# A change to a kernel

A Trainium2 kernel in raw Bass. Each change is traced through the code before it is run; then its result is given, and at the end why.

## The inputs

From the reference program:

~~~python
kernel_name = 'mk_flamingo_gated_d4_seqx_r8_41e615'
~~~

The reference program's inputs, by name, type and shape:

~~~text
x: float32 [4, 256, 256]
ctx_1024: float32 [4, 256, 128]
fside_BxSx2_0: float32 [4, 256, 2]
fside_BxS2xS2_0: float32 [4, 256, 256]
g_xattn: float32 [4]
g_ffn: float32 [4]
L0_xattn_in_proj_w: float32 [256, 128]
L0_xattn_conv_w: float32 [256, 4]
L0_xattn_conv_b: float32 [256]
L0_xattn_x_proj_w: float32 [40, 256]
L0_xattn_dt_proj_w: float32 [256, 8]
L0_xattn_dt_proj_b: float32 [256]
L0_xattn_A_log: float32 [256, 16]
L0_xattn_D: float32 [256]
L0_ffn_A: float32 [8, 64, 256]
L0_ffn_B: float32 [8, 256, 64]
L0_ffn_Wr: float32 [8, 256]
L0_ffn_br: float32 [8]
L1_xattn_Wq: float32 [256, 2048]
L1_xattn_Wk: float32 [128, 2048]
L1_xattn_Wv: float32 [128, 2048]
L1_xattn_Wo: float32 [2048, 256]
L1_xattn_gq: float32 [128]
L1_xattn_gk: float32 [128]
L1_ffn_w_gate: float32 [1024, 256]
L1_ffn_w_up: float32 [1024, 256]
L1_ffn_w_down: float32 [256, 1024]
L2_xattn_Wq: float32 [256, 256]
L2_xattn_Wkv: float32 [128, 512]
L2_xattn_Wout: float32 [256, 256]
L2_xattn_bout: float32 [256]
L2_ffn_gate_w: float32 [8, 256]
L2_ffn_w_up: float32 [8, 1024, 256]
L2_ffn_w_down: float32 [8, 256, 512]
L3_ffn_gate_w: float32 [256, 768]
L3_ffn_up_w: float32 [256, 768]
L3_ffn_down_w: float32 [768, 256]
L3_ffn_gate_scale: float32 [768]
L3_ffn_up_scale: float32 [768]
L3_ffn_down_scale: float32 [256]
~~~

## The kernel

This version passes the check below. Parts that the changes do not touch are left out, as marked.

~~~python
from contextlib import ExitStack
import numpy as np
import concourse.bass as bass
from concourse import mybir
ALU = mybir.AluOpType
ACT = mybir.ActivationFunctionType
AX = mybir.AxisListType
F32 = mybir.dt.float32
BF16 = mybir.dt.bfloat16
F16 = mybir.dt.float16
P = 128
NB, SEQ, DM = 4, 256, 256
NT = NB * SEQ // P
NTOK = NB * SEQ
DC = DM // P
CTX = 128
HALF = 512
# ... lines 18 to 25 left out
def await_count(engine, semaphore, value):
    if isinstance(value, int) and value <= 0:
        return
    engine.wait_ge(semaphore, value)
class Core:
    def __init__(self, nc, ctx, dram):
        self.nc, self.dram = nc, dram
        sb = lambda name, shape, dt=F32: ctx.enter_context(nc.sbuf_tensor(name, shape, dt))
        self.X = sb("X", [P, NT, DM])
        self.xn = sb("xn", [P, NT, DM])
        self.xnT = sb("xnT", [P, DC, NTOK])
        self.stats = sb("stats", [P, NT, 6])
        self.meanvar = sb("meanvar", [P, NT, 2])
        self.rstd = sb("rstd", [P, NT])
        self.ident = sb("ident", [P, P])
        self.identh = sb("identh", [P, P], BF16)
        self.ones = sb("ones", [P, P])
        self.eps = sb("eps", [P, 1])
        self.gates = sb("gates", [P, 8])
        self.bank = ctx.enter_context(nc.psum_tensor("bank", [P, 8, HALF], F32))
# ... lines 46 to 83 left out
        self.gs, self.us, self.ds = sb("gs", [P, FP_FF // P]), sb("us", [P, FP_FF // P]), sb("ds", [P, DM])
        self.amax_w = [sb(f"amax_w{r}", [P, c * NB]) for r, c in enumerate((DC, 1))]
    def stage(self, name):
        return Stage(self, name)
# ... lines 88 to 90 left out
class Stage:
    def __init__(self, core, name):
        self.core, self.nc, self.name = core, core.nc, name
# ... lines 94 to 97 left out
        self.stats_done = self.sem("stats_done")
        self.aggr_done = self.sem("aggr_done")
        self.root_done = self.sem("root_done")
        self.rstd_done = self.sem("rstd_done")
        self.xn_ready = self.sem("xn_ready")
        self.turned = self.sem("turned")
        self.xnT_ready = self.sem("xnT_ready")
# ... lines 105 to 110 left out
    def sem(self, name):
        self.semaphores.append(self.nc.alloc_semaphore(name=f"{self.name}_{name}"))
        return self.semaphores[-1]
    def look_ahead(self):
        self.ahead_stats, self.ahead_aggr, self.ahead_root = (self.sem(n) for n in ("ahead_stats", "ahead_aggr", "ahead_root"))
    def ahead_stats_of(self, dve, tiles):
        c = self.core
        for t in tiles:
            dve.bn_stats(c.stats[:, t, :], c.X[:, t, :]).then_inc(self.ahead_stats, 1)
    def ahead_aggr_of(self, dve, tiles):
        c = self.core
        for t in tiles:
            dve.wait_ge(self.ahead_stats, t + 1)
            dve.bn_aggr(c.meanvar[:, t, :], c.stats[:, t, :]).then_inc(self.ahead_aggr, 1)
    def ahead_roots(self, act, halves=range(2)):
        c = self.core
        for h in halves:
            cols = slice(h * NT // 2, (h + 1) * NT // 2)
            act.wait_ge(self.ahead_aggr, (h + 1) * NT // 2)
            act.activation(c.rstd[:, cols], c.meanvar[:, cols, 1], ACT.Sqrt, bias=c.eps[:, 0:1]).then_inc(self.ahead_root, 1)
    def ahead_reciprocal(self, dve, h):
        cols = slice(h * NT // 2, (h + 1) * NT // 2)
        dve.wait_ge(self.ahead_root, h + 1)
        dve.reciprocal(self.core.rstd[:, cols], self.core.rstd[:, cols])
    def normalise_vector(self, dve):
        c = self.core
        for t in range(NT):
            dve.tensor_scalar(c.xn[:, t, :], c.X[:, t, :], c.meanvar[:, t, 0:1], c.rstd[:, t:t + 1],
                              ALU.subtract, ALU.mult).then_inc(self.xn_ready, 1)
    def norm_vector(self, dve, complete=None):
        c = self.core
        halves = [range(h * NT // 2, (h + 1) * NT // 2) for h in range(2)]
        for h, tiles in enumerate(halves):
            if complete is not None:
                complete(h)
            for t in tiles:
                dve.bn_stats(c.stats[:, t, :], c.X[:, t, :]).then_inc(self.stats_done, 1)
            for t in tiles:
                dve.wait_ge(self.stats_done, t + 1)
                dve.bn_aggr(c.meanvar[:, t, :], c.stats[:, t, :]).then_inc(self.aggr_done, 1)
        for h, tiles in enumerate(halves):
            cols = slice(tiles[0], tiles[-1] + 1)
            dve.wait_ge(self.root_done, h + 1)
            dve.reciprocal(c.rstd[:, cols], c.rstd[:, cols]).then_inc(self.rstd_done, 1)
            dve.wait_ge(self.rstd_done, h + 1)
            for t in tiles:
                dve.tensor_scalar(c.xn[:, t, :], c.X[:, t, :], c.meanvar[:, t, 0:1], c.rstd[:, t:t + 1],
                                  ALU.subtract, ALU.mult).then_inc(self.xn_ready, 1)
    def norm_tensor(self, pe):
        c = self.core
        for t in range(NT):
            pe.wait_ge(self.xn_ready, t + 1)
            for k in range(DC):
                last = pe.transpose(c.bank[:, 2 * k + t // 4, (t % 4) * P:(t % 4 + 1) * P],
                                    c.xn[:, t, k * P:(k + 1) * P], c.ident[:, :])
            last.then_inc(self.turned, 1)
    def norm_root_half(self, act, h):
        c = self.core
        cols = slice(h * NT // 2, (h + 1) * NT // 2)
        act.wait_ge(self.aggr_done, (h + 1) * NT // 2)
        act.activation(c.rstd[:, cols], c.meanvar[:, cols, 1], ACT.Sqrt, bias=c.eps[:, 0:1]).then_inc(self.root_done, 1)
# ... lines 172 to 174 left out
    def norm_bring(self, act):
        c = self.core
        for h in range(2):
            act.wait_ge(self.turned, 4 * (h + 1))
            for k in range(DC):
                act.copy(c.xnT[:, k, h * HALF:(h + 1) * HALF], c.bank[:, 2 * k + h, :]).then_inc(self.xnT_ready, 1)
# ... lines 181 to 195 stand in the diff
    CC = 2
    XR = 2 * NS + DR
# ... lines 198 to 203 left out
    with core.stage("ssm") as s:
# ... lines 205 to 236 left out
        S = {n: s.sem(n) for n in names}
        b_in = [s.sem(f"b_in{r}") for r in range(NROW)]
        bank = core.bank
        gate = core.gates[:, 0:1]
        DT_BANK = (0, 6)
        two = lambda a: a.rearrange("p (h n) -> p h n", h=2)
# ... lines 243 to 252 left out
        with nc.Block() as block:
            @block.sync
            def _(sp):
# ... lines 256 to 259 left out
                sp.dma_start(core.ident[:, :], d["ident"]).then_inc(S["ident_s"], 16)
# ... lines 261 to 286 left out
            def _(pe):
                def keep_busy(n, at=7):
                    for _ in range(n):
                        pe.matmul(bank[:, at, 0:DM], core.blank[:, 0:P], core.blank[:, :], start=True, stop=True)
# ... lines 291 to 631 left out
def stage_lora_moe(core):
    nc, d = core.nc, core.dram
    NE, RANK = 8, 64
    ER = NE * RANK
    JC = ER // P
    with core.stage("lora") as s:
        wA, wB, wR, bias, rank8 = core.low_A, core.low_B, core.low_R, core.low_bias, core.low_rank8
# ... lines 639 to 655 left out
        core.vo_in = s.sem("vo_in")
# ... lines 657 to 659 left out
        h_done, masked, hot_ready, hot_turned, chosen_ready, spread_done, mask_ready, weight_ready, out_done, added = (
# ... lines 661 to 675 left out
        bank = core.bank
        lgp = bank[:, 4, 0:2 * P].rearrange("p (h j r) -> p j h r", h=2, j=4)[:, :, :, 0:NE]
        gate = core.gates[:, 4:5]
        with nc.Block() as block:
            @block.sync
            def _(sp):
                for i, n in enumerate(("l1_gate", "l1_up", "l1_down")):
                    sp.dma_start(raw[i][:, :].rearrange("p (c f) -> p c f", c=DC if i < 2 else BIT_FF // P),
                                 d[n].rearrange("(c p) f -> p c f", p=P)).then_inc(raw_in[i], 16)
                sp.dma_start(core.wk_in.rearrange("p (h n) -> p h n", h=16), d["l1x_k"].rearrange("h p n -> p h n")).then_inc(half_in[0], 16)
                sp.dma_start(core.ctxT_in, d["ctxT"]).then_inc(half_in[1], 16)
                sp.dma_start(core.ctx_nat[:, :].rearrange("p (t n) -> p t n", t=NT), d["ctx"].rearrange("(t p) n -> p t n", p=P)
                             ).then_inc(half_in[2], 16)
                sp.dma_start(core.wq_in.rearrange("p (h c n) -> p (h c) n", h=16, c=DC),
                             d["l1x_q"].rearrange("h (c p) n -> p (h c) n", p=P)).then_inc(half_in[3], 16)
                sp.dma_start(core.wvT_in, d["l1x_vT"].rearrange("h p n -> p h n")).then_inc(core.vo_in, 16)
                sp.dma_start(core.wo_in, d["l1x_o"].rearrange("h p n -> p h n")).then_inc(core.vo_in, 16)
# ... lines 693 to 757 left out
            def _(act):
                junk = core.wvo[:, :, :].rearrange("p h n -> p (h n)")
                wk_flat, ctxT_flat = core.wk_half[:, 0, :, :].rearrange("p h n -> p (h n)"), core.ctxT_half[:, 0, :]
                def weigh(src, kind, k):
                    cols = slice(k * NTOK, (k + 1) * NTOK)
# ... lines 763 to 766 left out
                def high(halves, src, kind, k):
                    cols = slice(k * NTOK, (k + 1) * NTOK)
# ... lines 769 to 804 left out
            def _(pool):
                pool.memset(sizes[:, :], 0.0).then_inc(sizes_clear, 1)
                core.clear_past()
            @block.vector
            def _(dve):
# ... lines 810 to 877 left out
                def scaled(i):
# ... lines 879 to 923 left out
def stage_attention_16(core):
    nc, d = core.nc, core.dram
    NH, HD = 16, 128
# ... lines 927 to 930 left out
    with core.stage("a16") as s:
# ... lines 932 to 938 left out
        wq_in, wq = s.sb("wq_in", [P, 2, DC * HD]), s.sb("wq", [P, 2, 2, DC * HD], F16)
# ... lines 940 to 947 left out
        bias = s.sb("bias", [P, 2, 2])
# ... lines 949 to 959 left out
        S = {n: s.sem(n) for n in names}
        s.look_ahead()
        bank = core.bank
        gate = core.gates[:, 1:2]
        RING, PAIRS = 3, NH // 2
# ... lines 965 to 974 left out
        with nc.Block() as block:
            @block.sync
            def _(sp):
                def load_q(h, p):
                    sp.dma_start(wq_in[:, p, :].rearrange("p (c n) -> p c n", c=DC),
                                 d["l1x_q"][bass.ds(h, 1)].rearrange("h (c p) n -> p (h c) n", p=P)).then_inc(wq_loaded[p], 16)
                sp.dma_start(gains[:, :], d["l1x_gains"]).then_inc(in_s, 16)
                for p in range(2):
                    load_q(p, p)
                for m in range(2):
                    with sp.Fori(1 - m, NH // 2) as i:
                        for p in range(2):
                            sp.wait_ge(S["wq_split"], 2 * i + (NH * m + p - 1))
                            load_q(2 * i + p, p)
            @block.tensor
            def _(pe):
# ... lines 991 to 1104 left out
                def mix(n, m, j):
# ... lines 1106 to 1108 left out
                    halves = (p_hi, p_lo)
# ... lines 1110 to 1128 left out
                def keep_busy(n):
                    for _ in range(n):
                        pe.matmul(bank[:, 0, :], wk[:, 0, 0, :], ctxT[:, 0, 0:HALF], start=True, stop=True)
# ... lines 1132 to 1182 left out
            def _(act):
# ... lines 1184 to 1254 left out
                def exps(n, p, j):
# ... lines 1256 to 1260 left out
                    for q in range(2):
                        last = act.activation(prob[:, j, q, :], bank[:, 2 + j, q * SEQ:(q + 1) * SEQ], ACT.Exp,
                                              scale=q_factor[:, p, 2 * j + q:2 * j + q + 1],
                                              bias=bias[:, j, q:q + 1], accum_out=total[:, j, q:q + 1])
                    last.then_inc(S["exp_done"], 1)
                def mix_high(n, j):
                    i = 2 * n + j
                    act.wait_ge(S["mix_done"], i + 1)
                    await_count(act, S["out_done"], 2 * n + (j - 1))
# ... lines 1270 to 1301 left out
                mix_high(2 * NH - 1, 0)
# ... lines 1303 to 1309 stand in the diff
                pool.memset(pick[:, :], 0.0).then_inc(consts, 1)
# ... lines 1311 to 1314 left out
                def query_high(n, p):
                    pool.wait_ge(wq_loaded[p], 8 * n + (16 - 8 * p))
                    await_count(pool, S["q_done"], n - 1)
                    pool.tensor_tensor(wq[:, p, 0, :], wq_in[:, p, :], core.half_scale[:, 2:3].to_broadcast([P, DC * HD]), ALU.mult
# ... lines 1319 to 1321 left out
                def key_square(n):
                    cols = slice(n % 2 * HALF, (n % 2 + 1) * HALF)
                    pool.wait_ge(S["k_brought"], n + 1)
                    await_count(pool, S["k_sums"], n // 4 - 1)
                    pool.tensor_tensor(k_sq[:, n // 4 % 2, n // 2 % 2, cols], keys[:, n // 2, cols], keys[:, n // 2, cols], ALU.mult
# ... lines 1327 to 1354 left out
            def _(dve):
# ... lines 1356 to 1374 left out
                def xn_low(i):
                    h, c = i // DC, i % DC
                    dve.wait_ge(S["xn_hi"], i + 1)
                    cols = slice(h * HALF, (h + 1) * HALF)
# ... lines 1379 to 1451 left out
                def invert(n, j):
# ... lines 1453 to 1455 left out
                    dve.reciprocal(inverse[:, j, :], total[:, j, :]).then_inc(S["inv_ready"], 1)
# ... lines 1457 to 1462 left out
                def mix_low(n, j):
                    i = 2 * n + j
                    dve.wait_ge(S["mix_hi_ready"], i + 1)
                    await_count(dve, S["out_done"], 2 * n + (j - 1))
                    dve.scalar_tensor_tensor(mix_half[:, 1, j, :], bank[:, 5, 0:SEQ], 1.0 / P_SCALE, mix_half[:, 0, j, :],
                                             ALU.mult, ALU.subtract).then_inc(S["mix_ready"], 1)
                def add(m, j):
                    dve.wait_ge(S["vo_step"], 9)
                    dve.wait_ge(S["out_done"], 2 * NH * (m + 1) - 1 + j)
# ... lines 1472 to 1475 left out
                    last.then_inc(S["added"], 1)
# ... lines 1477 to 1523 left out
                dve.wait_ge(S["added"], 2)
                s.ahead_stats_of(dve, range(NT // 2))
                bring(2 * NH - 1, 1)
                s.ahead_aggr_of(dve, range(NT // 2))
# ... lines 1528 to 1534 stand in the diff
    FC = FF // P
# ... lines 1536 to 1538 left out
    with core.stage("bit") as s:
        tern, wback = core.tern, core.wback
        w_gate, w_up = (tern[i][:, :].rearrange("p (c f) -> p c f", c=DC) for i in range(2))
        w_down = tern[2][:, :].rearrange("p (c f) -> p c f", c=FC)
# ... lines 1543 to 1546 left out
        xqT = s.sb("xqT", [P, DC, NTOK], BF16)
# ... lines 1548 to 1552 left out
        amax2, qscale2, back2 = (s.sb(n, [P, NT]) for n in ("amax2", "qscale2", "back2"))
        out_scale = s.sb("out_scale", [P, 1])
        fq = s.sb("fq", [P, 2, FF], BF16)
        fqT = s.sb("fqT", [P, 2, FC, P], BF16)
# ... lines 1557 to 1559 left out
        gate_up, silu_done, inter_ready, inter_turned, interT_ready = (s.sem(n) for n in (
            "gate_up", "silu_done", "inter_ready", "inter_turned", "interT_ready"))
        negated = s.sem("negated")
        up_done, h_copied = s.sem("up_done"), s.sem("h_copied")
        h_done, h_read, fq_ready, fq_turned, fqT_ready, out_done, added = (s.sem(n) for n in (
            "h_done", "h_read", "fq_ready", "fq_turned", "fqT_ready", "out_done", "added"))
        s.look_ahead()
        bank = core.bank
# ... lines 1568 to 1573 stand in the diff
                for k in range(2):
                    sp.dma_start(hadamard[:, k, :], d["hadamard"]).then_inc(consts, 16)
            @block.tensor
            def _(pe):
# ... lines 1578 to 1584 left out
                def gate_and_up(n):
                    t, h = n // 2, n % 2
                    pe.wait_ge(xqT_ready, t + 1)
                    await_count(pe, silu_done, n)
                    await_count(pe, up_done, n)
# ... lines 1590 to 1593 left out
                    last.then_inc(gate_up, 1)
# ... lines 1595 to 1612 left out
                def turn_fq(t):
                    pe.wait_ge(fq_ready, t + 1)
                    if t >= 1:
                        pe.wait_ge(fqT_ready, t)
                    for j in range(FC):
                        last = pe.transpose(half_bf(5)[:, j * P:(j + 1) * P], fq[:, t % 2, j * P:(j + 1) * P],
                                            core.identh[:, :])
# ... lines 1620 to 1628 stand in the diff
                turn_xq(1)
                gate_and_up(0)
# ... lines 1631 to 1634 left out
                for n in range(2 * NT):
# ... lines 1636 to 1638 left out
                    if n % 2 == 0 and n >= 6:
                        down(n // 2 - 3)
                    transform(n)
                    if n in (2, 3):
                        turn_xq(2 * n)
# ... lines 1644 to 1658 stand in the diff
                    act.copy(xqT[:, :, t * P:(t + 1) * P], half_bf(XQ_BANK[t % 2])[:, 0:DC * P].rearrange("p (c n) -> p c n", c=DC)
                             ).then_inc(xqT_ready, 1)
                def silu_of(n):
                    act.wait_ge(gate_up, n + 1)
                    if n >= 2:
                        act.wait_ge(inter_ready, n - 1)
                    act.activation(silu[:, n % 2, :], bank[:, 0, :], ACT.Silu, scale=gback[:, n // 2:n // 2 + 1]
                                   ).then_inc(silu_done, 1)
                    act.activation(up[:, n % 2, :], bank[:, 1, :], ACT.Copy, scale=uback[:, n // 2:n // 2 + 1]
                                   ).then_inc(up_done, 1)
# ... lines 1669 to 1677 left out
                def bring_fq(t):
                    act.wait_ge(fq_turned, t + 1)
                    if t >= 2:
                        act.wait_ge(out_done, t - 1)
                    act.copy(fqT[:, t % 2, :, :], half_bf(5)).then_inc(fqT_ready, 1)
# ... lines 1683 to 1690 left out
                for n in range(2 * NT):
# ... lines 1692 to 1697 left out
                        bring_xq(2 * n)
                        bring_xq(2 * n + 1)
# ... lines 1700 to 1707 stand in the diff
                core.clear_past()
                pool.wait_ge(consts, 2 * 16)
                pool.tensor_scalar(hadamard[:, 2, :], hadamard[:, 1, :], -1.0, None, ALU.mult).then_inc(negated, 1)
                def inter_of(n):
                    pool.wait_ge(silu_done, n + 1)
                    pool.wait_ge(up_done, n + 1)
                    await_count(pool, inter_turned, n - 1)
                    pool.tensor_tensor(inter[:, n % 2, :], up[:, n % 2, :], silu[:, n % 2, :], ALU.mult).then_inc(inter_ready, 1)
                for n in range(2 * NT):
                    inter_of(n)
            @block.vector
            def _(dve):
                steps = [0]
                def chain(ins):
                    steps[0] += 1
# ... lines 1723 to 1740 stand in the diff
                    dve.wait_ge(s.xn_ready, tiles[-1] + 1)
                    chain(dve.tensor_reduce(amax[:, cols], core.xn[:, cols, :], AX.X, ALU.max, apply_absolute_value=True))
                    chain(dve.tensor_scalar(amax[:, cols], amax[:, cols], EPS, None, ALU.max))
                    chain(dve.reciprocal(qscale[:, cols], amax[:, cols]))
                    chain(dve.tensor_scalar(qscale[:, cols], qscale[:, cols], QMAX, None, ALU.mult))
                    for t in tiles[0::2]:
# ... lines 1747 to 1749 left out
                        if t == tiles[0]:
                            chain(dve.reciprocal(back[:, cols], qscale[:, cols]))
# ... lines 1752 to 1754 left out
                                              ).then_inc(xq_ready, 1)
                        if t == tiles[0]:
# ... lines 1757 to 1763 stand in the diff
                def butterflies(t):
                    dve.wait_ge(h_done, 2 * t + 2)
                    f0, f1 = fly[:, 0, :], fly[:, 1, :]
                    pair = lambda a, m: a.rearrange("p (a two b) -> p a two b", two=2, b=m * P)
# ... lines 1768 to 1774 left out
                    col = slice(t, t + 1)
                    chain(dve.tensor_reduce(amax2[:, col], f1, AX.X, ALU.max, apply_absolute_value=True))
                    chain(dve.tensor_scalar(amax2[:, col], amax2[:, col], 1.0 / 128, EPS / 4, ALU.mult, ALU.max))
                    chain(dve.reciprocal(qscale2[:, col], amax2[:, col]))
                    chain(dve.tensor_scalar(f0, f1, qscale2[:, col], ROUND, ALU.mult, ALU.add))
                    if t >= 2:
                        dve.wait_ge(fq_turned, t - 1)
                    dve.tensor_scalar(fq[:, t % 2, :], f0, ROUND, QMAX - 1, ALU.subtract, ALU.min).then_inc(fq_ready, 1)
# ... lines 1783 to 1789 stand in the diff
                    s.ahead_stats_of(dve, range(t, t + 1))
                for t in range(NT):
# ... lines 1792 to 1797 left out
                s.ahead_aggr_of(dve, range(NT // 2))
# ... lines 1799 to 1801 left out
                s.ahead_aggr_of(dve, range(NT // 2, NT))
                for h in range(2):
                    s.ahead_reciprocal(dve, h)
def stage_attention_32(core):
    nc, d = core.nc, core.dram
    NH, HD = 32, 8
# ... lines 1808 to 1825 left out
    with core.stage("a32") as s:
        s.look_ahead()
        wq, wkv, wout = core.turn_q, core.turn_kv, s.sb("wout", [P, DC, DM])
# ... lines 1829 to 1850 left out
        S = {n: s.sem(n) for n in names}
        placed = [s.sem(f"placed{k}") for k in range(NSH)]
        bank = core.bank
# ... lines 1854 to 1861 left out
        with nc.Block() as block:
            @block.sync
            def _(sp):
                sp.dma_start(ctxT[:, :], d["ctxT"]).then_inc(S["ctx_in"], 16)
                sp.dma_start(wout[:, :, :], d["l2x_out"].rearrange("(c p) n -> p c n", p=P)).then_inc(S["w_in"], 16)
                sp.dma_start(bout[:, :], d["l2x_bout"].partition_broadcast(P)).then_inc(S["w_in"], 16)
                for n in range(NBLOCK):
                    b, u = n // (NQ // 2), 2 * (n % (NQ // 2))
                    sp.wait_ge(S["shift_ready"], n + 1)
                    for k in range(2):
                        sp.dma_start(q_stack[SHIFT:P:ROWS, u + k, b * SEQ:(b + 1) * SEQ],
                                     shift[QUAD * k:QUAD * (k + 1), n % NSH, :]).then_inc(placed[n % NSH], 16)
                    if 2 <= n < 2 + EARLY:
                        load_expert(sp, core, n - 2).then_inc(S["experts_in"], 16)
                    elif 2 + EARLY <= n < 2 + 2 * EARLY:
                        load_expert_back(sp, core, n - 2 - EARLY).then_inc(S["experts_in"], 16)
# ... lines 1878 to 1887 stand in the diff
                        pe.matmul(bank[:, t % 3, 0:DM], core.xnT[:, c, t * P:(t + 1) * P], wq[:, c, :],
# ... lines 1889 to 1894 stand in the diff
                def turn(t):
# ... lines 1896 to 1906 left out
                def keep_busy(n, into):
                    for _ in range(n):
                        pe.matmul(bank[:, into, :], k_stack[:, 0, 0:P], k_stack[:, 0, 0:HALF], start=True, stop=True)
# ... lines 1910 to 2037 left out
                for t in range(NT):
# ... lines 2039 to 2041 left out
                    if t >= 2:
                        pe.wait_ge(S["added"], t - 1)
                    for c in range(DC):
                        last = pe.matmul(bank[:, 2 + t % 2, 0:DM], attnT[:, t % 2, c, :], wout[:, c, :], start=c == 0, stop=c == DC - 1)
                    last.then_inc(S["out_done"], 1)
            @block.scalar
            def _(act):
                act.copy(ident16[:, :], core.ident[:, :]).then_inc(S["ident16_ready"], 1)
# ... lines 2050 to 2108 left out
                act.preload_act_table_set("sqrt_and_others")
                bring_quad(NSTEP - 2)
                bring_quad(NSTEP - 1)
                for t in range(NT):
                    act.wait_ge(S["attn_turned"], t + 1)
                    if t >= 2:
                        act.wait_ge(S["out_done"], t - 1)
                    act.copy(attnT[:, t % 2, :, :], bank[:, t % 2, 0:DM].rearrange("p (c n) -> p c n", c=DC)
                             ).then_inc(S["attnT_ready"], 1)
# ... lines 2118 to 2123 stand in the diff
                pool.memset(slots[:, :, 1, :, SHIFT:SHIFT + 1], SHIFT_ONE).then_inc(S["slots_clear"], 1)
                pool.memset(values[:, :, :, HD:VW], 1.0).then_inc(S["values_one"], 1)
# ... lines 2126 to 2144 left out
                pool.wait_ge(s.xn_ready, NT)
                pool.tensor_scalar(bout[:, :], bout[:, :], gate, None, ALU.mult).then_inc(S["bias_added"], 1)
                pool.wait_ge(S["bias_added"], 1)
                pool.tensor_tensor(core.X[:, :, :], core.X[:, :, :], bout[:, :].unsqueeze(1).to_broadcast([P, NT, DM]), ALU.add
# ... lines 2149 to 2156 stand in the diff
                def rotate(t):
                    if t >= 2:
# ... lines 2159 to 2161 left out
                    for e in range(2):
                        last = dve.tensor_tensor(at(crossed[:, t % 2, :], e), at(bank[:, t % 3, :], 1 - e),
                                                 wide(sin8[:, t, :, :].rearrange("p k (n two) -> p k n two", two=2)[:, :, :, e]), ALU.mult)
# ... lines 2165 to 2184 left out
                def normalise(f):
# ... lines 2186 to 2188 left out
                    dve.reciprocal(inverse[:, f % 2, :, :], turned[:, :, :, HD]).then_inc(S["inv_done"], 1)
# ... lines 2190 to 2209 left out
                for t in range(NT):
                    dve.wait_ge(S["out_done"], t + 1)
                    dve.scalar_tensor_tensor(core.X[:, t, :], bank[:, 2 + t % 2, 0:DM], gate, core.X[:, t, :],
                                             ALU.mult, ALU.add).then_inc(S["added"], 1)
                    if t >= 1:
                        dve.wait_ge(S["added"], t)
# ... lines 2216 to 2218 left out
                dve.wait_ge(S["added"], NT)
# ... lines 2220 to 2229 left out
def stage_moe(core):
    nc, d = core.nc, core.dram
    NE, FF = 8, 512
    JC = FF // P
# ... lines 2234 to 2236 left out
    PAIRS, TAGS = 2 * NT, 5
    FP_STEP = 5
    FP_CHUNKS = (DC, DC, FP_FF // P)
    with core.stage("moe") as s:
# ... lines 2241 to 2247 left out
        before, ones_h = s.sb("before", [P, P], BF16), s.sb("ones_h", [P, P], BF16)
# ... lines 2249 to 2282 left out
        core.x_back = [s.sem(f"x_back{h}") for h in range(2)]
        x_in = [s.sem(f"x_in{k}") for k in range(XBUF)]
        x_turned, xT_ready, up_done, silu_done, mixed, a_turned, aT_ready, down_done, y_ready = (s.sem(n) for n in (
            "x_turned", "xT_ready", "up_done", "silu_done", "mixed", "a_turned", "aT_ready", "down_done", "y_ready"))
        bank = core.bank
# ... lines 2288 to 2296 left out
        with nc.Block() as block:
# ... lines 2298 to 2328 left out
            def _(pe):
# ... lines 2330 to 2389 left out
                def down(i):
                    e = experts[i]
                    pe.wait_ge(aT_ready, i + 1)
                    if i >= 2:
                        pe.wait_ge(y_ready, i - 1)
                    for j in range(JC):
                        last = pe.matmul(bank[:, 6 + i % 2, 0:DM], aT[:, i % 2, j, :],
                                         wdn[:, bass.ds(e, 1), j * DM:(j + 1) * DM].rearrange("p e f -> p (e f)"),
                                         start=j == 0, stop=j == JC - 1)
                    last.then_inc(down_done, 1)
                def keep_busy(n):
                    for _ in range(n):
                        pe.matmul(bank[:, 4, :], core.ident[:, :], core.xnT[:, 0, 0:HALF], start=True, stop=True)
# ... lines 2403 to 2512 left out
            def _(dve):
# ... lines 2514 to 2560 left out
                halves = [slice(h * PAIRS // 2, (h + 1) * PAIRS // 2) for h in range(2)]
# ... lines 2562 to 2630 left out
def stage_smooth_quant(core):
    nc, d = core.nc, core.dram
    EPS, QMAX = 1e-6, 127.0
    CHUNKS = (DC, 1)
    with core.stage("sq") as s:
# ... lines 2636 to 2653 left out
        wq = [s.sb(f"wq{r}", [P, NT, wide(r)], BF16) for r in range(2)]
        xqT = [s.sb(f"xqT{r}", [P, CHUNKS[r], NTOK], BF16) for r in range(2)]
# ... lines 2656 to 2659 left out
        both = lambda n: [s.sem(f"{n}{r}") for r in range(2)]
# ... lines 2661 to 2665 left out
        silu_done, a_ready, a_turned, times, added = (s.sem(n) for n in (
            "silu_done", "a_ready", "a_turned", "times", "added"))
        bank = core.bank
# ... lines 2669 to 2676 left out
        with nc.Block() as block:
            @block.sync
            def _(sp):
                sp.wait_ge(core.x_back[1], 16)
                sp.dma_start(w_nat[0][:, :, :], d["l3x_w"].rearrange("(t p) n -> p t n", p=P)).then_inc(w_in, 16)
                sp.dma_start(w_nat[1][:, :, :], d["ctx"].rearrange("(t p) n -> p t n", p=P)).then_inc(c_in, 16)
            @block.tensor
            def _(pe):
                def keep_busy(n):
                    for _ in range(n):
                        pe.matmul(bank[:, 7, 0:2 * P], core.ones[:, :], core.ones[:, :].unsqueeze(1).to_broadcast([P, 2, P]),
                                  start=True, stop=True)
# ... lines 2689 to 2779 left out
            def _(pool):
                pool.memset(shift[:, :], ROUND).then_inc(shift_ready, 1)
                for t in range(NT - 2):
                    pool.wait_ge(used[1], t + 1)
                    pool.tensor_tensor(core.X[:, t, :], core.X[:, t, :], hidden[:, t, :], ALU.add).then_inc(times, 1)
            @block.vector
            def _(dve):
# ... lines 2787 to 2848 left out
                for h in range(2):
                    dve.wait_ge(silu_done, h + 1)
# ... lines 2851 to 2860 left out
                for t in range(NT - 2, NT):
                    dve.wait_ge(used[1], t + 1)
                    dve.tensor_tensor(core.X[:, t, :], core.X[:, t, :], hidden[:, t, :], ALU.add).then_inc(added, 1)
                for h in range(2):
                    for t in range(4 * h, 4 * h + 4):
                        if t < NT - 2:
                            dve.wait_ge(times, t + 1)
                        else:
                            dve.wait_ge(added, t - NT + 3)
                        s.ahead_stats_of(dve, range(t, t + 1))
                    s.ahead_aggr_of(dve, range(4 * h, 4 * h + 4))
                for h in range(2):
                    s.ahead_reciprocal(dve, h)
def stage_fp8_ffn(core):
    nc, d = core.nc, core.dram
    FF = 768
    JC = FF // P
    with core.stage("fp8") as s:
        x_hi, x_lo = s.sb("x_hi", [P, DC, NTOK], F16), s.sb("x_lo", [P, DC, NTOK], F16)
        gs, us, ds = core.gs, core.us, core.ds
        silu, fuse = s.sb("silu", [P, 2, HALF]), s.sb("fuse", [P, 2, HALF])
        f_rest = s.sb("f_rest", [P, 2, HALF])
        f_parts = [s.sb(f"f_part{i}", [P, JC, NTOK], BF16) for i in range(3)]
# ... lines 2884 to 2891 stand in the diff
        gate = core.gates[:, 7:8]
        def part_of(i, n):
            return f_parts[i][:, n % JC, n // JC * HALF:(n // JC + 1) * HALF]
        with nc.Block() as block:
            @block.tensor
            def _(pe):
                s.norm_tensor(pe)
                for h in range(2):
                    pe.wait_ge(x_ready, DC * (h + 1))
                    for j in range(JC):
                        n = h * JC + j
                        if n >= 2:
                            pe.wait_ge(fused, n - 1)
                        for k in range(2):
                            for c in range(DC):
                                for x in (x_hi, x_lo):
                                    last = pe.matmul(bank[:, 4 + 2 * (n % 2) + k, :], w3[k][:, c, j * P:(j + 1) * P],
                                                     x[:, c, h * HALF:(h + 1) * HALF], start=c == 0 and x is x_hi,
                                                     stop=c == DC - 1 and x is x_lo)
# ... lines 2911 to 2923 stand in the diff
                for h in range(2):
                    act.wait_ge(s.turned, 4 * (h + 1))
                    for c in range(DC):
                        act.activation(x_hi[:, c, h * HALF:(h + 1) * HALF], bank[:, 2 * c + h, :], ACT.Copy, scale=X_SCALE
                                       ).then_inc(x_hi_ready, 1)
                def silu_of(n):
                    act.wait_ge(gate_up, n + 1)
                    if n >= 2:
                        act.wait_ge(fused, n - 1)
                    act.activation(silu[:, n % 2, :], bank[:, 4 + 2 * (n % 2), :], ACT.Silu,
                                   scale=gs[:, n % JC:n % JC + 1]).then_inc(silu_done, 1)
                def high_part(n):
                    act.wait_ge(fused, n + 1)
                    act.copy(part_of(0, n), fuse[:, n % 2, :]).then_inc(f_hi, 1)
                silu_of(0)
                for n in range(2 * JC):
                    if n + 1 < 2 * JC:
                        silu_of(n + 1)
                    high_part(n)
                    if n >= 1:
                        act.wait_ge(f_rested, n)
                        act.copy(part_of(1, n - 1), f_rest[:, (n - 1) % 2, :]).then_inc(f_mid, 1)
                act.wait_ge(f_rested, 2 * JC)
                act.copy(part_of(1, 2 * JC - 1), f_rest[:, 1, :]).then_inc(f_mid, 1)
            @block.gpsimd
            def _(pool):
                for n in range(2 * JC):
                    pool.wait_ge(f_hi, n + 1)
                    await_count(pool, f_lo, n - 1)
                    await_count(pool, f_mid, n - 1)
                    pool.tensor_tensor(f_rest[:, n % 2, :], fuse[:, n % 2, :], part_of(0, n), ALU.subtract
                                       ).then_inc(f_rested, 1)
            @block.vector
            def _(dve):
                s.normalise_vector(dve)
                for h in range(2):
                    half = slice(h * HALF, (h + 1) * HALF)
                    for c in range(DC):
                        dve.wait_ge(x_hi_ready, 2 * h + c + 1)
                        dve.scalar_tensor_tensor(x_lo[:, c, half], bank[:, 2 * c + h, :], X_SCALE, x_hi[:, c, half],
                                                 ALU.mult, ALU.subtract).then_inc(x_ready, 1)
                def low_part(n):
                    dve.wait_ge(f_mid, n + 1)
                    dve.tensor_tensor(part_of(2, n), f_rest[:, n % 2, :], part_of(1, n), ALU.subtract).then_inc(f_lo, 1)
                for n in range(2 * JC):
                    dve.wait_ge(silu_done, n + 1)
                    j = n % JC
                    await_count(dve, f_hi, n - 1)
                    await_count(dve, f_rested, n - 1)
                    dve.scalar_tensor_tensor(fuse[:, n % 2, :], bank[:, 5 + 2 * (n % 2), :],
                                             us[:, j:j + 1], silu[:, n % 2, :], ALU.mult, ALU.mult).then_inc(fused, 1)
                    if n >= 2:
                        low_part(n - 2)
# ... lines 2977 to 2986 stand in the diff
                                             ALU.mult, ALU.add).then_inc(added, 1)
def build(nc, dram):
    with ExitStack() as ctx:
        core = Core(nc, ctx, dram)
# ... lines 2991 to 3002 left out
        with ExitStack() as held:
            core.hold_rounded(held)
            with ExitStack() as experts:
                core.hold_experts(experts)
                stage_attention_32(core)
# ... lines 3008 to 3014 stand in the diff
    return {
# ... lines 3016 to 3068 left out
def kernel(**inputs):
# ... lines 3070 to 3074 left out
    arrays, dram = {}, {}
    for group in (_layouts(_np, {k: _np.asarray(v) for k, v in inputs.items()}), _constants(_np)):
        for name, a in group.items():
            a = _np.ascontiguousarray(a)
            arrays[f"in_{name}_dram"] = a
            dram[name] = nc.dram_tensor(f"in_{name}_dram", a.shape, _mybir.dt.from_np(a.dtype), kind="ExternalInput").ap()
    dram["out"] = nc.dram_tensor("out_0_dram", (NTOK, DM), F32, kind="ExternalOutput").ap()
# ... lines 3082 to 3084 left out
~~~

## The check

Each version is built for the chip and then run in the instruction-level simulator with its race detector on. The run must end, and the outputs must be finite and agree with the reference within bounds. A version can fail by a data race, a semaphore race, a deadlock, NaN or inf, wrong values, a read of memory that it has not written, or a refusal by the build. The simulator fills memory that was never written with NaN and refuses most reads of bytes that still belong to an earlier tile.

## Change 1, to the kernel above

~~~diff
--- before.py
+++ after.py
@@ -181,15 +181,6 @@
     def norm_scalar(self, act):
         self.norm_root(act)
         self.norm_bring(act)
-def stage_store(core):
-    nc, d = core.nc, core.dram
-    with core.stage("store") as s:
-        stored = s.sem("stored")
-        with nc.Block() as block:
-            @block.sync
-            def _(sp):
-                sp.dma_start(d["out"].rearrange("(t p) d -> p t d", p=P), core.X[:, :, :]).then_inc(stored, 16)
-                sp.wait_ge(stored, 16)
 def stage_ssm(core):
     nc, d = core.nc, core.dram
     NS, TAPS, DR = 16, 4, 8
@@ -1303,7 +1294,7 @@
                 high_part(2 * NH - 1, 1)
                 mix_high(2 * NH - 1, 1)
                 act.preload_act_table_set("sqrt_and_others")
-                s.ahead_roots(act, range(1))
+                s.ahead_roots(act)
             @block.gpsimd
             def _(pool):
                 pool.memset(ln_scale[:, :], LN_SCALE).then_inc(consts, 1)
@@ -1528,7 +1519,11 @@
                 mix_low(2 * NH - 1, 1)
                 for j in range(2):
                     add(1, j)
-                s.ahead_reciprocal(dve, 0)
+                    dve.wait_ge(S["added"], 3 + j)
+                    s.ahead_stats_of(dve, range(4 + 2 * j, 6 + 2 * j))
+                s.ahead_aggr_of(dve, range(NT // 2, NT))
+                for h in range(2):
+                    s.ahead_reciprocal(dve, h)
 def stage_bitnet(core):
     nc, d = core.nc, core.dram
     FF = 1024
@@ -1568,6 +1563,7 @@
         gate = core.gates[:, 5:6]
         half_bf = lambda b: bank[:, b, :].bitcast(BF16)
         XQ_BANK = (5, 7)
+        DOWN_BANK = (6,) * (NT - 2) + (0, 1)
         with nc.Block() as block:
             @block.sync
             def _(sp):
@@ -1620,9 +1616,13 @@
                     last.then_inc(fq_turned, 1)
                 def down(t):
                     pe.wait_ge(fqT_ready, t + 1)
-                    await_count(pe, added, t)
+                    if t < NT - 2:
+                        await_count(pe, added, t)
+                    else:
+                        pe.wait_ge(silu_done, 2 * NT)
+                        pe.wait_ge(up_done, 2 * NT)
                     for j in range(FC):
-                        last = pe.matmul(bank[:, 6, 0:DM], fqT[:, t % 2, j, :], w_down[:, j, :],
+                        last = pe.matmul(bank[:, DOWN_BANK[t], 0:DM], fqT[:, t % 2, j, :], w_down[:, j, :],
                                          start=j == 0, stop=j == FC - 1)
                     last.then_inc(out_done, 1)
                 turn_xq(0)
@@ -1644,15 +1644,20 @@
                         turn_xq(2 * n + 1)
                     if n % 2 == 1 and n >= 5:
                         turn_fq(n // 2 - 2)
+                def keep_busy(n):
+                    for _ in range(n):
+                        pe.matmul(bank[:, 7, :], xqT[:, 0, 0:P], w_gate[:, 0, 0:HALF], start=True, stop=True)
                 down(NT - 3)
-                for t in (NT - 2, NT - 1):
-                    turn_fq(t)
-                    down(t)
+                turn_fq(NT - 2)
+                keep_busy(4)
+                down(NT - 2)
+                keep_busy(6)
+                turn_fq(NT - 1)
+                keep_busy(4)
+                down(NT - 1)
+                keep_busy(8)
             @block.scalar
             def _(act):
-                act.wait_ge(s.aggr_done, NT // 2)
-                act.activation(core.rstd[:, NT // 2:NT], core.meanvar[:, NT // 2:NT, 1], ACT.Sqrt, bias=core.eps[:, 0:1]
-                               ).then_inc(s.root_done, 1)
                 act.preload_act_table_set("silu_and_others")
                 def bring_xq(t):
                     act.wait_ge(xq_turned, t + 1)
@@ -1700,8 +1705,8 @@
                     if n % 2 == 1 and n >= 5:
                         bring_fq(n // 2 - 2)
                 bring_fq(NT - 2)
+                act.preload_act_table_set("sqrt_and_others")
                 bring_fq(NT - 1)
-                act.preload_act_table_set("sqrt_and_others")
                 s.ahead_roots(act)
             @block.gpsimd
             def _(pool):
@@ -1723,18 +1728,8 @@
                     ins.then_inc(step, 1)
                     dve.wait_ge(step, steps[0])
                 halves = [range(h * NT // 2, (h + 1) * NT // 2) for h in range(2)]
-                def second_statistics():
-                    for t in halves[1]:
-                        dve.bn_stats(core.stats[:, t, :], core.X[:, t, :]).then_inc(s.stats_done, 1)
-                    for i, t in enumerate(halves[1]):
-                        dve.wait_ge(s.stats_done, i + 1)
-                        dve.bn_aggr(core.meanvar[:, t, :], core.stats[:, t, :]).then_inc(s.aggr_done, 1)
                 def quantize(h, tiles):
                     cols = slice(tiles[0], tiles[-1] + 1)
-                    if h == 1:
-                        dve.wait_ge(s.root_done, 1)
-                        dve.reciprocal(core.rstd[:, cols], core.rstd[:, cols]).then_inc(s.rstd_done, 1)
-                        dve.wait_ge(s.rstd_done, 1)
                     for t in tiles:
                         dve.tensor_scalar(core.xn[:, t, :], core.X[:, t, :], core.meanvar[:, t, 0:1], core.rstd[:, t:t + 1],
                                           ALU.subtract, ALU.mult).then_inc(s.xn_ready, 1)
@@ -1757,7 +1752,6 @@
                             chain(dve.tensor_scalar(gback[:, cols], back[:, cols], wback[:, 0:1], None, ALU.mult))
                             dve.tensor_scalar(uback[:, cols], back[:, cols], wback[:, 1:2], None, ALU.mult).then_inc(xq_scaled, 1)
                 quantize(0, halves[0])
-                second_statistics()
                 quantize(1, halves[1])
                 dve.wait_ge(xq_scaled, 2)
                 chain(dve.tensor_scalar(out_scale[:, :], wback[:, 2:3], gate, 1.0 / 32, ALU.mult, ALU.mult))
@@ -1783,7 +1777,7 @@
                     chain(dve.tensor_tensor(back2[:, col], amax2[:, col], out_scale[:, :], ALU.mult))
                 def add(t):
                     dve.wait_ge(out_done, t + 1)
-                    dve.scalar_tensor_tensor(core.X[:, t, :], bank[:, 6, 0:DM], back2[:, t:t + 1], core.X[:, t, :],
+                    dve.scalar_tensor_tensor(core.X[:, t, :], bank[:, DOWN_BANK[t], 0:DM], back2[:, t:t + 1], core.X[:, t, :],
                                              ALU.mult, ALU.add).then_inc(added, 1)
                 def statistics(t):
                     dve.wait_ge(added, t + 1)
@@ -1878,10 +1872,14 @@
                 sp.wait_ge(S["experts_in"], 2 * EARLY * 16)
             @block.tensor
             def _(pe):
+                for _ in range(3):
+                    pe.matmul(bank[:, 5, :], core.ident[:, :], wq[:, :, :].rearrange("p c n -> p (c n)"), start=True, stop=True)
                 s.norm_tensor(pe)
                 pe.wait_ge(S["ctx_in"], 16)
-                pe.wait_ge(s.xnT_ready, 4)
+                pe.wait_ge(s.xnT_ready, 2)
                 def project(t):
+                    if t == 1:
+                        pe.wait_ge(s.xnT_ready, 4)
                     if t >= 3:
                         pe.wait_ge(S["crossed_r"], t - 2)
                     for c in range(DC):
@@ -1889,6 +1887,8 @@
                                   start=c == 0, stop=c == DC - 1)
                     pe.matmul(bank[:, t % 3, DM:2 * DM], ctxT[:, t * P:(t + 1) * P], wkv[:, 0:DM], start=True, stop=True
                               ).then_inc(S["qk_done"], 1)
+                    if t == 0:
+                        pe.wait_ge(s.xnT_ready, 4)
                     await_count(pe, S["v_ready"], t)
                     pe.matmul(bank[:, 3, 0:DM], ctxT[:, t * P:(t + 1) * P], wkv[:, DM:2 * DM], start=True, stop=True
                               ).then_inc(S["values_done"], 1)
@@ -2118,6 +2118,7 @@
                 s.ahead_roots(act)
             @block.gpsimd
             def _(pool):
+                pool.wait_ge(s.xn_ready, NT)
                 pool.memset(slots[:, :, :, :, :].rearrange("p i k h n -> p (i k h n)").bitcast(mybir.dt.uint32), 0
                             ).then_inc(S["slots_clear"], 1)
                 pool.wait_ge(S["slots_clear"], 1)
@@ -2149,8 +2150,8 @@
                                    ).then_inc(S["bias_added"], 1)
             @block.vector
             def _(dve):
+                s.normalise_vector(dve)
                 dve.memset(bank[:, 6:8, 0:SEQ], 0.0).then_inc(S["banks_clear"], 1)
-                s.normalise_vector(dve)
                 heads = lambda a: a.rearrange("p (k h n) -> p k h n", k=2, n=HD)
                 wide = lambda a: a.unsqueeze(2).to_broadcast([P, 2, NH, a.shape[-1]])
                 at = lambda a, e: a.rearrange("p (k h n two) -> p k h n two", k=2, two=2, n=HD // 2)[:, :, :, :, e]
@@ -2884,8 +2885,8 @@
         scaled = s.sb("scaled", [P, 2, DM])
         x_hi_ready, x_ready, f_hi, f_rested, f_mid, f_lo = (s.sem(n) for n in (
             "x_hi_ready", "x_ready", "f_hi", "f_rested", "f_mid", "f_lo"))
-        gate_up, silu_done, fused, out_done, times, added = (s.sem(n) for n in (
-            "gate_up", "silu_done", "fused", "out_done", "times", "added"))
+        gate_up, silu_done, fused, out_done, times, added, stored = (s.sem(n) for n in (
+            "gate_up", "silu_done", "fused", "out_done", "times", "added", "stored"))
         bank = core.bank
         split = lambda i, a: a[:, :].rearrange("p (c f) -> p c f", c=(DC, DC, JC)[i])
         w3 = [split(i, w) for i, w in enumerate(core.rounded_w)]
@@ -2911,13 +2912,22 @@
                         last.then_inc(gate_up, 1)
                 for t in range(NT):
                     pe.wait_ge(f_lo, JC * (t // 4 + 1))
+                    if t == 4:
+                        pe.wait_ge(fused, 2 * JC)
                     for j in range(JC):
                         for i in range(3):
-                            last = pe.matmul(bank[:, t // 2, (t % 2) * DM:(t % 2 + 1) * DM],
+                            last = pe.matmul(bank[:, t, 0:DM],
                                              f_parts[i][:, j, t * P:(t + 1) * P], w3[2][:, j, :],
                                              start=j == 0 and i == 0, stop=j == JC - 1 and i == 2)
-                    if t % 2 == 1:
-                        last.then_inc(out_done, 1)
+                    last.then_inc(out_done, 1)
+            @block.sync
+            def _(sp):
+                out_tiles = d["out"].rearrange("(t p) d -> p t d", p=P)
+                for k in range(4):
+                    two = slice(2 * k, 2 * k + 2)
+                    sp.wait_ge(added, 2 * k + 2)
+                    sp.dma_start(out_tiles[:, two, :], core.X[:, two, :]).then_inc(stored, 16)
+                sp.wait_ge(stored, 4 * 16)
             @block.scalar
             def _(act):
                 act.preload_act_table_set("silu_and_others")
@@ -2977,10 +2987,10 @@
                 low_part(2 * JC - 2)
                 low_part(2 * JC - 1)
                 for t in range(NT):
-                    dve.wait_ge(out_done, t // 2 + 1)
+                    dve.wait_ge(out_done, t + 1)
                     if t >= 2:
                         dve.wait_ge(added, t - 1)
-                    dve.tensor_tensor(scaled[:, t % 2, :], bank[:, t // 2, (t % 2) * DM:(t % 2 + 1) * DM], ds[:, :],
+                    dve.tensor_tensor(scaled[:, t % 2, :], bank[:, t, 0:DM], ds[:, :],
                                       ALU.mult).then_inc(times, 1)
                     dve.wait_ge(times, t + 1)
                     dve.scalar_tensor_tensor(core.X[:, t, :], scaled[:, t % 2, :], gate, core.X[:, t, :],
@@ -3008,7 +3018,6 @@
                 stage_moe(core)
             stage_smooth_quant(core)
             stage_fp8_ffn(core)
-        stage_store(core)
 def _layouts(np, i):
     flat = lambda a: a.reshape(-1, a.shape[-1])
     T = lambda a: a.T
~~~

### Trace

1. The diff, hunk by hunk.
 - `stage_store` is deleted, with its `stored` semaphore and the DMA from X to out.
 - a16 scalar: `ahead_roots(act)` now covers both halves.
 - a16 vector: after each `add(1, j)` come a wait on `added` and statistics of tiles 4 to 7, then aggregation and both reciprocals.
 - bit: `DOWN_BANK` is 6 for t = 0..5, then 0 and 1, and `down` has new waits. `keep_busy` writes bank 7.
 - bit scalar: the second-half root goes, and the sqrt preload moves before `bring_fq(7)`.
 - bit vector: `second_statistics` and the root wait and reciprocal go, and `add` reads `DOWN_BANK[t]`.
 - a32 tensor: three matmuls into bank 5, and the wait `xnT_ready` 4 is split into 2 and then 4.
 - a32 gpsimd: a wait on `xn_ready` comes first. a32 vector: normalise comes before the memset of banks 6 and 7.
 - fp8: new `stored`, output banks 0..7, `out_done` per tile, and a sync block storing two tiles per DMA.
 - `build` loses the store call.

2. a16 statistics. The vector queue already waits `added` 2 after m = 0. `add(1,0)` brings it to 3 and `add(1,1)` to 4, because each call ends in one `last.then_inc(S["added"], 1)`. The waits are `3 + j`: 3, then 4. Tiles read are 4,5 for j = 0 and 6,7 for j = 1. The tile index inside `add` is left out. With SEQ = 256 a batch is two tiles, and `out_done` is waited at 2*NH*(m+1)-1+j = 63 and 64, one batch after the other, which agrees. The same-engine read of X has its semaphore wait, which the Trainium skill's VectorE page requires.

3. Does aggregation or the root run early? `ahead_stats` reaches 4 from the first half, 6 and then 8. Aggregation for t = 4..7 waits 5..8. `ahead_aggr` becomes 8, and the scalar root for h = 1 waits exactly (1+1)*8/2 = 8. The reciprocal for h = 0 waits root 1 and for h = 1 waits root 2. Scalar waits on vector and vector waits on scalar, but the aggregation comes before any reciprocal, so there is no cycle.

4. bit without its own second half. Who writes `meanvar[:, 4:8]` and `rstd[:, 4:8]` before `quantize(1, ...)`? Step 3's a16 instructions do, in the preceding block. X is not changed between. The removed waits on `aggr_done`, `root_done` and `rstd_done` go together with their increments. No printed wait on them remains in bit. The old scalar wait for `aggr_done` 4 would have hung had it stayed, but it is deleted as well.

5. bit `down` for t = 6 and 7. Banks 0 and 1 hold gate and up: `silu_of(n)` reads bank 0 and then bank 1, incrementing `silu_done` and `up_done`. The last n is 15, so both counts end at 16, and the new waits are 2*NT = 16. Every read of both banks has finished before `down(6)`. Do those waits block? The scalar queue issues them, and `silu_of`'s own waits are on `gate_up` and `inter_ready` only, all issued earlier by tensor and gpsimd. `add(6)` waits `out_done` 7 and reads bank 0. `add(7)` waits 8 and reads bank 1. For t = 5 `added` 5 is waited, and bank 6 is reused safely. No later matmul touches bank 6.
   `fqT` slot t % 2: `bring_fq(7)` waits `out_done` 6, so `down(5)` has read slot 1. That line is unchanged.

6. `keep_busy` in bit writes bank 7 and reads `xqT[:, 0, 0:P]` and `w_gate[:, 0, 0:512]`. xqT is BF16 and written by the scalar copies. The `xqT_ready` waits in `gate_and_up` reach 8, so the reads of bank 7 by `bring_xq` (odd t, the last t = 7) are complete. Could h or the inter transpose also sit in bank 7, with `butterflies(7)` reading it meanwhile? The bank numbers of `transform` are left out. Banks 0, 1, 5, 6 and 7 are claimed on the printed lines, leaving 2, 3 and 4 for one inter bank and h. That fits, and no printed line shows bank 7 used otherwise. Output is 512 fp32, one bank.

7. Sqrt preload before `bring_fq(7)`: only a copy follows, and the Trainium skill's ScalarE page says copy is in every set. The last Silu is before it.

8. a32 warm matmuls: `core.ident` against `wq` as 2*256 = 512 columns into bank 5. Who fills `core.turn_q`? The load is left out; `project` itself has no wait of this stage's own for wq, so it was filled in an earlier stage. Transposes use banks 0..3, and the vector memset uses 6 and 7. Nobody printed reads bank 5 at this point.

9. Split of `xnT_ready`. `norm_bring` order: h = 0 reads bank 0 (count 1) and bank 2 (count 2), h = 1 reads bank 1 (3) and bank 3 (4). `project(0)` after count 2 writes bank 0, whose reader is done, and reads xnT columns 0:128 of both chunks, which are in half 0. Its values matmul writes bank 3, still being read by scalar for h = 1, but `if t == 0: pe.wait_ge(s.xnT_ready, 4)` stands before it. `project(1)` writes bank 1 after count 4. Does scalar need tensor for count 4? It needs `turned` 8, issued in `norm_tensor` earlier. The suspected bank conflict is closed.

10. gpsimd now begins with `xn_ready` 8. `normalise_vector` is first on the vector queue and waits for nothing, so the wait is met. `banks_clear` just comes later. No instruction before `xn_ready` needs gpsimd.

11. fp8 output banks. t = 0..3 write banks 0..3. Their readers are `x_hi` copies and `x_lo`, closed by `x_ready` 4 before the h = 1 gate matmuls. t = 4..7 write banks 4..7, read by Silu and the fuse instruction. At t = 4 `fused` 12 is waited, and fuse 12 followed `silu_done` 12, so both readers are complete. `out_done` goes 1..8, and vector waits t + 1 with `bank[:, t, 0:DM]`. Scaled slots keep `added` t - 1. Accumulation has one start per bank.

12. Store. The DMA for k waits `added` 2, 4, 6, 8, and each tile's X write increments it once in order, so tiles 2k and 2k+1 are final. Vector then writes other tiles only. Four DMAs give 64, and the single wait is 64. The Trainium skill's DMA page warns of intermediate counts on a shared semaphore, but only the full total is waited. All 1024 rows are covered.

13. Weighing. No fault is found on the printed lines. The riskiest new access is the bank 7 filler beside unseen bank assignments in bit. Among visible ones it is `project(0)` next to `norm_bring`, closed by the wait for 4 before bank 3. The forecast is that the version passes.

Verdict before the run: it passes the check (chance of passing: 84 in 100).

### Result

The version passed the check. It also gave the right result on a Trainium2 chip.

## Why change 1 passed

A near version failed with a data race:

~~~text
PsumBankConflict: PSUM bank conflict (core 0): PE WRITE(bank) and the earlier Activation READ(bank) both use PSUM bank 3, partitions 0-31, and nothing orders them: the earlier instruction is Activation instruction #718 and engine PE is only synchronized with Activation instructions through #716.
Prior Instruction I-7232 : ACT TensorCopy out=[dt.float32@xnT_set+1536:[[2048, 128], [1, 512]]] in=[dt.float32@bank_set+1536:[[4096, 128], [1, 512]]]  update:S[a32_xnT_ready]++1
[cut]
~~~

From that version to this one:

~~~diff
--- before.py
+++ after.py
@@ -1877,6 +1877,8 @@
                 s.norm_tensor(pe)
                 pe.wait_ge(S["ctx_in"], 16)
+                pe.wait_ge(s.xnT_ready, 2)
                 def project(t):
-                    pe.wait_ge(s.xnT_ready, 2 * (t // 4 + 1))
+                    if t == 1:
+                        pe.wait_ge(s.xnT_ready, 4)
                     if t >= 3:
                         pe.wait_ge(S["crossed_r"], t - 2)
@@ -1886,4 +1888,6 @@
                     pe.matmul(bank[:, t % 3, DM:2 * DM], ctxT[:, t * P:(t + 1) * P], wkv[:, 0:DM], start=True, stop=True
                               ).then_inc(S["qk_done"], 1)
+                    if t == 0:
+                        pe.wait_ge(s.xnT_ready, 4)
                     await_count(pe, S["v_ready"], t)
                     pe.matmul(bank[:, 3, 0:DM], ctxT[:, t * P:(t + 1) * P], wkv[:, DM:2 * DM], start=True, stop=True
~~~

The easiest place to break is `project(0)` in the a32 stage, which now starts after only half of the bring. `norm_bring` copies bank 0 (count 1), bank 2 (2), bank 1 (3) and bank 3 (4). With `pe.wait_ge(s.xnT_ready, 2)`, the q and k matmuls write bank 0, whose copy is finished; the q matmuls read half 0 of xnT, also finished, and the k matmul reads ctxT. The values matmul writes `bank[:, 3, 0:DM]`, whose reader is the fourth copy. The `if t == 0: pe.wait_ge(s.xnT_ready, 4)` before it orders the two, and `await_count(pe, S["v_ready"], t)` does nothing at t = 0.

The near version had only `2 * (t // 4 + 1)`, which is 2 for t = 0 to 3. Its message names ACT #718, reading bank offset 1536 = 3 * 512 and writing xnT offset 1536 = 1024 + 512, so k = 1, h = 1. PE was synchronized only through #716, the second copy. The message does not print the PE instruction; it is likely the t = 0 values matmul. The deciding rule, from the Trainium skill's PSUM page and the message, is that two engines on one bank and quadrant need an order. Before the passing `project(1)` writes bank 1, count 4 has already been waited.

The trace in hindsight. The forecast was right. Step 9 decided it: it listed the four copies, found the bank 3 write after count 2, and closed it with the t = 0 wait; the near version's message names the same bank and the same fourth copy. Step 2 leaned on the left-out body of `add`, step 6 on left-out bank numbers of `transform` (its "leaving 2, 3 and 4" was a guess), and step 8 on the unprinted load of `wq`. The pass settles these for the check: no unordered bank 7 access, no unwritten `wq` and no bad tile order was reported. The chip gave the right result as well.

To carry over. When a wait for a whole set of PSUM evacuations is split so that matmuls start after part of them, list which copy reads each bank and compare its count with every bank that the early matmuls write, side outputs such as the values matmul included.
